# Spacing out the indirect row gathers of the attention stage on the GpSimd queue

A Trainium2 kernel in raw Bass, reviewed for correctness before it was run.

## The reference

~~~python
import numpy as np
import jax
import jax.numpy as jnp
def _softmax(x, axis=-1):
    return jax.nn.softmax(x, axis=axis)
def _gelu(x):
    return jax.nn.gelu(x, approximate=True)
def _silu(x):
    return jax.nn.silu(x)
def _sigmoid(x):
    return jax.nn.sigmoid(x)
def _layernorm(x, axis=-1, eps=1e-05):
    m = jnp.mean(x, axis=axis, keepdims=True)
    v = jnp.var(x, axis=axis, keepdims=True)
    return (x - m) / jnp.sqrt(v + eps)
def _scatter_add(tgt, idx, src, axis=0):
    return tgt.at[idx].add(src)
def _segment_sum(src, seg, n):
    return jax.ops.segment_sum(src, seg, n)
kernel_name = 'mk_gnn_ffn_d1_gnn_r8_17f448'
def setup_inputs(seed: int=0):
    np.random.seed(seed)
    _w = jnp.asarray
    def _rec_inputs():
        import jax
        import jax.numpy as jnp
        _gk = jax.random.key(seed)
        x = -0.0003713 + 1 * jax.random.normal(jax.random.fold_in(_gk, 1), (6250, 256), jnp.float32)
        _s = jax.random.randint(jax.random.fold_in(_gk, 2), (100000,), 0, 6250, jnp.int32)
        _d = jax.random.randint(jax.random.fold_in(_gk, 3), (100000,), 0, 6250, jnp.int32)
        _loop = jnp.arange(6250, dtype=jnp.int32)
        src = jnp.concatenate([_s, _d, _loop])
        dst = jnp.concatenate([_d, _s, _loop])
        _o = jnp.argsort(dst, stable=True)
        src = src[_o]
        dst = dst[_o]
        edge_attr_64 = 0.000189758 + 1.00013 * jax.random.normal(jax.random.fold_in(_gk, 11), (206250, 64), jnp.float32)
        return (x, src, dst, edge_attr_64)
    x, src, dst, edge_attr_64 = _rec_inputs()
    def _L0_gnn_setup():
        import jax, jax.numpy as jnp
        import numpy as np
        N, E, HID, HEADS, EDIM = (6250, 100000, 256, 8, 64)
        C = HID // HEADS
        def _layernorm(x, g, b, eps=1e-05):
            mu = jnp.mean(x, axis=-1, keepdims=True)
            var = jnp.var(x, axis=-1, keepdims=True)
            return (x - mu) * jax.lax.rsqrt(var + eps) * g + b
        def _transformer_conv(x, edge_index, edge_attr, Wq, bq, Wk, bk, Wv, bv, We, Wskip, bskip, Wbeta):
            n = x.shape[0]
            src, dst = (edge_index[0], edge_index[1])
            q = (x @ Wq.T + bq).reshape(n, HEADS, C)
            k = (x @ Wk.T + bk).reshape(n, HEADS, C)
            v = (x @ Wv.T + bv).reshape(n, HEADS, C)
            e = (edge_attr @ We.T).reshape(-1, HEADS, C)
            k_e = k[src] + e
            v_e = v[src] + e
            alpha = jnp.sum(q[dst] * k_e, axis=-1) / np.sqrt(C)
            amax = jax.ops.segment_max(alpha, dst, num_segments=n)
            amax = jnp.where(jnp.isfinite(amax), amax, 0.0)
            ex = jnp.exp(alpha - amax[dst])
            denom = jax.ops.segment_sum(ex, dst, num_segments=n)
            alpha = ex / (denom[dst] + 1e-16)
            out = jax.ops.segment_sum(v_e * alpha[..., None], dst, num_segments=n)
            out = out.reshape(n, HEADS * C)
            x_r = x @ Wskip.T + bskip
            beta = jax.nn.sigmoid(jnp.concatenate([out, x_r, out - x_r], axis=-1) @ Wbeta.T)
            return beta * x_r + (1.0 - beta) * out
        key = jax.random.key(seed)
        ks = jax.random.split(key, 20)
        s_in = 1.0 / np.sqrt(HID)
        s_e = 1.0 / np.sqrt(EDIM)
        s_ff = 1.0 / np.sqrt(4 * HID)
        s_b = 1.0 / np.sqrt(3 * HID)
        return {'x': jax.random.normal(ks[0], (N, HID), jnp.float32), 'edge_index': jax.random.randint(ks[1], (2, E), 0, N, jnp.int32), 'edge_attr': jax.random.normal(ks[2], (E, EDIM), jnp.float32), 'Wq': jax.random.uniform(ks[3], (HID, HID), jnp.float32, -s_in, s_in), 'bq': jnp.zeros((HID,), jnp.float32), 'Wk': jax.random.uniform(ks[4], (HID, HID), jnp.float32, -s_in, s_in), 'bk': jnp.zeros((HID,), jnp.float32), 'Wv': jax.random.uniform(ks[5], (HID, HID), jnp.float32, -s_in, s_in), 'bv': jnp.zeros((HID,), jnp.float32), 'We': jax.random.uniform(ks[6], (HID, EDIM), jnp.float32, -s_e, s_e), 'Wskip': jax.random.uniform(ks[7], (HID, HID), jnp.float32, -s_in, s_in), 'bskip': jnp.zeros((HID,), jnp.float32), 'Wbeta': jax.random.uniform(ks[8], (1, 3 * HID), jnp.float32, -s_b, s_b), 'ln1_g': jnp.ones((HID,), jnp.float32), 'ln1_b': jnp.zeros((HID,), jnp.float32), 'ln2_g': jnp.ones((HID,), jnp.float32), 'ln2_b': jnp.zeros((HID,), jnp.float32), 'W1': jax.random.uniform(ks[9], (4 * HID, HID), jnp.float32, -s_in, s_in), 'b1': jnp.zeros((4 * HID,), jnp.float32), 'W2': jax.random.uniform(ks[10], (HID, 4 * HID), jnp.float32, -s_ff, s_ff), 'b2': jnp.zeros((HID,), jnp.float32)}
    _L0_gnn_all = _L0_gnn_setup()
    _L0_gnn_in = {k: v for k, v in _L0_gnn_all.items() if k in ('Wq', 'bq', 'Wk', 'bk', 'Wv', 'bv', 'We', 'Wskip', 'bskip', 'Wbeta', 'ln1_g', 'ln1_b', 'ln2_g', 'ln2_b', 'W1', 'b1', 'W2', 'b2')}
    del _L0_gnn_all
    def _L0_ffn_setup():
        import jax, jax.numpy as jnp
        import numpy as np
        B, A = (512, 8)
        IN, OUT = (256, 256)
        SH1, SH2 = (256, 128)
        EH1, EH2 = (128, 64)
        E, TOPK = (4, 2)
        def _shared_mlp(x, W1, b1, W2, b2, W3, b3):
            h = jax.nn.relu(x @ W1 + b1)
            h = jax.nn.relu(h @ W2 + b2)
            return h @ W3 + b3
        def _experts_mlp(x, eW1, eb1, eW2, eb2, eW3, eb3):
            h = jax.nn.relu(jnp.einsum('baf,efh->ebah', x, eW1) + eb1[:, None, None, :])
            h = jax.nn.relu(jnp.einsum('ebah,ehg->ebag', h, eW2) + eb2[:, None, None, :])
            o = jnp.einsum('ebag,ego->ebao', h, eW3) + eb3[:, None, None, :]
            return jnp.moveaxis(o, 0, -1)
        key = jax.random.key(seed)
        ks = jax.random.split(key, 16)
        s = 0.05
        return {'x': jax.random.normal(ks[0], (B, A, IN), jnp.float32), 'sW1': jax.random.normal(ks[1], (IN, SH1), jnp.float32) * s, 'sb1': jnp.zeros((SH1,), jnp.float32), 'sW2': jax.random.normal(ks[2], (SH1, SH2), jnp.float32) * s, 'sb2': jnp.zeros((SH2,), jnp.float32), 'sW3': jax.random.normal(ks[3], (SH2, OUT), jnp.float32) * s, 'sb3': jnp.zeros((OUT,), jnp.float32), 'eW1': jax.random.normal(ks[4], (E, IN, EH1), jnp.float32) * s, 'eb1': jnp.zeros((E, EH1), jnp.float32), 'eW2': jax.random.normal(ks[5], (E, EH1, EH2), jnp.float32) * s, 'eb2': jnp.zeros((E, EH2), jnp.float32), 'eW3': jax.random.normal(ks[6], (E, EH2, OUT), jnp.float32) * s, 'eb3': jnp.zeros((E, OUT), jnp.float32), 'gW': jax.random.normal(ks[7], (IN, E), jnp.float32) * s, 'gb': jnp.zeros((E,), jnp.float32)}
    _L0_ffn_all = _L0_ffn_setup()
    _L0_ffn_in = {k: v for k, v in _L0_ffn_all.items() if k in ('sW1', 'sb1', 'sW2', 'sb2', 'sW3', 'sb3', 'eW1', 'eb1', 'eW2', 'eb2', 'eW3', 'eb3', 'gW', 'gb')}
    del _L0_ffn_all
    return {'x': x, 'src': src, 'dst': dst, 'edge_attr_64': edge_attr_64, 'L0_gnn_Wq': _L0_gnn_in['Wq'], 'L0_gnn_bq': _L0_gnn_in['bq'], 'L0_gnn_Wk': _L0_gnn_in['Wk'], 'L0_gnn_bk': _L0_gnn_in['bk'], 'L0_gnn_Wv': _L0_gnn_in['Wv'], 'L0_gnn_bv': _L0_gnn_in['bv'], 'L0_gnn_We': _L0_gnn_in['We'], 'L0_gnn_Wskip': _L0_gnn_in['Wskip'], 'L0_gnn_bskip': _L0_gnn_in['bskip'], 'L0_gnn_Wbeta': _L0_gnn_in['Wbeta'], 'L0_gnn_ln1_g': _L0_gnn_in['ln1_g'], 'L0_gnn_ln1_b': _L0_gnn_in['ln1_b'], 'L0_gnn_ln2_g': _L0_gnn_in['ln2_g'], 'L0_gnn_ln2_b': _L0_gnn_in['ln2_b'], 'L0_gnn_W1': _L0_gnn_in['W1'], 'L0_gnn_b1': _L0_gnn_in['b1'], 'L0_gnn_W2': _L0_gnn_in['W2'], 'L0_gnn_b2': _L0_gnn_in['b2'], 'L0_ffn_sW1': _L0_ffn_in['sW1'], 'L0_ffn_sb1': _L0_ffn_in['sb1'], 'L0_ffn_sW2': _L0_ffn_in['sW2'], 'L0_ffn_sb2': _L0_ffn_in['sb2'], 'L0_ffn_sW3': _L0_ffn_in['sW3'], 'L0_ffn_sb3': _L0_ffn_in['sb3'], 'L0_ffn_eW1': _L0_ffn_in['eW1'], 'L0_ffn_eb1': _L0_ffn_in['eb1'], 'L0_ffn_eW2': _L0_ffn_in['eW2'], 'L0_ffn_eb2': _L0_ffn_in['eb2'], 'L0_ffn_eW3': _L0_ffn_in['eW3'], 'L0_ffn_eb3': _L0_ffn_in['eb3'], 'L0_ffn_gW': _L0_ffn_in['gW'], 'L0_ffn_gb': _L0_ffn_in['gb']}
def reference(x, src, dst, edge_attr_64, L0_gnn_Wq, L0_gnn_bq, L0_gnn_Wk, L0_gnn_bk, L0_gnn_Wv, L0_gnn_bv, L0_gnn_We, L0_gnn_Wskip, L0_gnn_bskip, L0_gnn_Wbeta, L0_gnn_ln1_g, L0_gnn_ln1_b, L0_gnn_ln2_g, L0_gnn_ln2_b, L0_gnn_W1, L0_gnn_b1, L0_gnn_W2, L0_gnn_b2, L0_ffn_sW1, L0_ffn_sb1, L0_ffn_sW2, L0_ffn_sb2, L0_ffn_sW3, L0_ffn_sb3, L0_ffn_eW1, L0_ffn_eb1, L0_ffn_eW2, L0_ffn_eb2, L0_ffn_eW3, L0_ffn_eb3, L0_ffn_gW, L0_ffn_gb):
    import jax
    import jax.numpy as jnp
    def _L0_gnn_ref(x, edge_index, edge_attr, Wq, bq, Wk, bk, Wv, bv, We, Wskip, bskip, Wbeta, ln1_g, ln1_b, ln2_g, ln2_b, W1, b1, W2, b2):
        import jax, jax.numpy as jnp
        import numpy as np
        N, E, HID, HEADS, EDIM = (6250, 100000, 256, 8, 64)
        C = HID // HEADS
        def _layernorm(x, g, b, eps=1e-05):
            mu = jnp.mean(x, axis=-1, keepdims=True)
            var = jnp.var(x, axis=-1, keepdims=True)
            return (x - mu) * jax.lax.rsqrt(var + eps) * g + b
        def _transformer_conv(x, edge_index, edge_attr, Wq, bq, Wk, bk, Wv, bv, We, Wskip, bskip, Wbeta):
            n = x.shape[0]
            src, dst = (edge_index[0], edge_index[1])
            q = (x @ Wq.T + bq).reshape(n, HEADS, C)
            k = (x @ Wk.T + bk).reshape(n, HEADS, C)
            v = (x @ Wv.T + bv).reshape(n, HEADS, C)
            e = (edge_attr @ We.T).reshape(-1, HEADS, C)
            k_e = k[src] + e
            v_e = v[src] + e
            alpha = jnp.sum(q[dst] * k_e, axis=-1) / np.sqrt(C)
            amax = jax.ops.segment_max(alpha, dst, num_segments=n)
            amax = jnp.where(jnp.isfinite(amax), amax, 0.0)
            ex = jnp.exp(alpha - amax[dst])
            denom = jax.ops.segment_sum(ex, dst, num_segments=n)
            alpha = ex / (denom[dst] + 1e-16)
            out = jax.ops.segment_sum(v_e * alpha[..., None], dst, num_segments=n)
            out = out.reshape(n, HEADS * C)
            x_r = x @ Wskip.T + bskip
            beta = jax.nn.sigmoid(jnp.concatenate([out, x_r, out - x_r], axis=-1) @ Wbeta.T)
            return beta * x_r + (1.0 - beta) * out
        h = _transformer_conv(x, edge_index, edge_attr, Wq, bq, Wk, bk, Wv, bv, We, Wskip, bskip, Wbeta)
        x = _layernorm(x + h, ln1_g, ln1_b)
        h = jax.nn.gelu(x @ W1.T + b1, approximate=False) @ W2.T + b2
        return _layernorm(x + h, ln2_g, ln2_b)
    def _L0_ffn_ref(x, sW1, sb1, sW2, sb2, sW3, sb3, eW1, eb1, eW2, eb2, eW3, eb3, gW, gb):
        import jax, jax.numpy as jnp
        import numpy as np
        B, A = (512, 8)
        IN, OUT = (256, 256)
        SH1, SH2 = (256, 128)
        EH1, EH2 = (128, 64)
        E, TOPK = (4, 2)
        def _shared_mlp(x, W1, b1, W2, b2, W3, b3):
            h = jax.nn.relu(x @ W1 + b1)
            h = jax.nn.relu(h @ W2 + b2)
            return h @ W3 + b3
        def _experts_mlp(x, eW1, eb1, eW2, eb2, eW3, eb3):
            h = jax.nn.relu(jnp.einsum('baf,efh->ebah', x, eW1) + eb1[:, None, None, :])
            h = jax.nn.relu(jnp.einsum('ebah,ehg->ebag', h, eW2) + eb2[:, None, None, :])
            o = jnp.einsum('ebag,ego->ebao', h, eW3) + eb3[:, None, None, :]
            return jnp.moveaxis(o, 0, -1)
        all_out = _experts_mlp(x, eW1, eb1, eW2, eb2, eW3, eb3)
        shared = _shared_mlp(x, sW1, sb1, sW2, sb2, sW3, sb3)
        gates = jax.nn.softmax(x @ gW + gb, axis=-1)
        topv, topi = jax.lax.top_k(gates, TOPK)
        topw = jax.nn.softmax(topv, axis=-1)
        sel = jnp.take_along_axis(all_out, topi[:, :, None, :], axis=-1)
        gated = jnp.sum(sel * topw[:, :, None, :], axis=-1)
        return shared + gated
    edge_index = jnp.stack([src, dst])
    x = x + _L0_gnn_ref(_layernorm(x, axis=-1), edge_index, edge_attr_64, L0_gnn_Wq, L0_gnn_bq, L0_gnn_Wk, L0_gnn_bk, L0_gnn_Wv, L0_gnn_bv, L0_gnn_We, L0_gnn_Wskip, L0_gnn_bskip, L0_gnn_Wbeta, L0_gnn_ln1_g, L0_gnn_ln1_b, L0_gnn_ln2_g, L0_gnn_ln2_b, L0_gnn_W1, L0_gnn_b1, L0_gnn_W2, L0_gnn_b2)
    x = x + _L0_ffn_ref(_layernorm(x, axis=-1)[None], L0_ffn_sW1, L0_ffn_sb1, L0_ffn_sW2, L0_ffn_sb2, L0_ffn_sW3, L0_ffn_sb3, L0_ffn_eW1, L0_ffn_eb1, L0_ffn_eW2, L0_ffn_eb2, L0_ffn_eW3, L0_ffn_eb3, L0_ffn_gW, L0_ffn_gb)[0]
    return x
_drawn_inputs = setup_inputs
def setup_inputs(seed=0):
    import zlib
    import numpy as np
    out = dict(_drawn_inputs(seed))
    spreads = {'L0_gnn_bq': (0.0, 0.8),
     'L0_gnn_bk': (0.0, 2.0),
     'L0_gnn_bv': (0.0, 0.276),
     'L0_gnn_bskip': (0.0, 0.317),
     'L0_gnn_ln1_g': (1.0, 0.2),
     'L0_gnn_ln1_b': (0.0, 0.1),
     'L0_gnn_ln2_g': (1.0, 0.2),
     'L0_gnn_ln2_b': (0.0, 0.1),
     'L0_gnn_b1': (0.0, 0.463),
     'L0_gnn_b2': (0.0, 0.1),
     'L0_ffn_sb1': (0.0, 0.772),
     'L0_ffn_sb2': (0.0, 0.373),
     'L0_ffn_sb3': (0.0, 0.1),
     'L0_ffn_eb1': (0.0, 2.0),
     'L0_ffn_eb2': (0.0, 0.8),
     'L0_ffn_eb3': (0.0, 0.1),
     'L0_ffn_gb': (0.0, 0.687)}
    factors = {'L0_gnn_Wk': 3.831}
    for name, (base, spread) in spreads.items():
        noise = np.random.default_rng([zlib.crc32(name.encode()), seed]).standard_normal(out[name].shape)
        drawn = base * np.exp(spread * noise) if base else spread * noise
        out[name] = jnp.asarray(drawn.astype(out[name].dtype))
    for name, factor in factors.items():
        out[name] = (out[name] * factor).astype(out[name].dtype)
    return out
~~~

## The kernel before

This version passed the check below.

Parts that the change does not touch are left out, as marked.

~~~python
from contextlib import ExitStack
import numpy as np
import concourse.bass as bass
from concourse import mybir
F32 = mybir.dt.float32
I32 = mybir.dt.int32
U32 = mybir.dt.uint32
ALU = mybir.AluOpType
ACT = mybir.ActivationFunctionType
AX = mybir.AxisListType
P = 128
BIG = 1.0e30
FLOOR = 1.0e29
LN_EPS = 1e-5
def mean_and_var(dve, ch, stats, mean, var, n):
    ch.step(dve.tensor_tensor(mean[:, :], stats[:, :, 1], stats[:, :, 4], ALU.subtract))
    ch.step(dve.tensor_tensor(var[:, :], mean[:, :], mean[:, :], ALU.mult))
    ch.step(dve.scalar_tensor_tensor(out=var[:, :], in0=var[:, :], scalar=n / 4.0, in1=stats[:, :, 2], op0=ALU.mult, op1=ALU.add))
    ch.step(dve.tensor_tensor(var[:, :], var[:, :], stats[:, :, 5], ALU.add))
    ch.step(dve.tensor_scalar(var[:, :], var[:, :], 1.0 / n, None, ALU.mult))
    ch.step(dve.tensor_tensor(mean[:, :], stats[:, :, 1], stats[:, :, 4], ALU.add))
    ch.step(dve.tensor_scalar(mean[:, :], mean[:, :], 0.5, None, ALU.mult))
def build(nc, a, out):
    N = out.shape[0]
    D = a["x"].shape[1]
    NP = a["x"].shape[0]
    NB = NP // P
    H = 8
    C = D // H
    DE = a["edge_attr"].shape[1]
    GN = P // H
    GB = P // GN
    NG = NB * GB
    T = a["tiles"]
    CH = T * P
    E = a["edges"]
    NCH = a["dst"].shape[0] // P
    KD = D // P
    CW = C + 1
    SCALE = 1.0 / float(np.sqrt(C))
    SLOTS = 4
    W7 = 7 if NB % 7 == 0 else 1
    N7 = NB // W7
    HID = a["W1T"].shape[1]
    KH = HID // P
    NE = a["gW"].shape[1]
    EH2 = a["eW2"].shape[2]
    ON = GN // 2
    NO = 2 * NG
    OW = CH // 2
    TO = T // 2
    HP = P // 2
    SW = OW + HP
    KB = SW // P
    HR = P // C
    assert T == 5 and KB * P == SW and DE == HP
    KV = 2 * D
    FP = KV + DE
    ZW = D + DE
    K3 = DE + GN
    BC = -(-(NO + 1) // P)
    SKIP = float(1 << 17)
    assert NP <= SKIP / 2
    xn_d = nc.dram_tensor("xn_rows", [NP, D], F32, kind="Internal").ap()
    kv_d = nc.dram_tensor("kv_rows", [NP, KV], F32, kind="Internal").ap()
    q_d = nc.dram_tensor("q_cols", [KD, P, NP + P], F32, kind="Internal").ap()
    src_d = nc.dram_tensor("src_front", [HP + a["src"].shape[0]], I32, kind="Internal").ap()
    bk_d = nc.dram_tensor("bk_row", [D], F32, kind="Internal").ap()
    bound_d = nc.dram_tensor("bounds", [BC * P], I32, kind="Internal").ap()
# ... lines 70 to 75 left out
    def sem(name):
        return top.enter_context(nc.semaphore(name))
# ... lines 78 to 84 left out
    with top:
        def sbt(stack, name, shape, dt=F32):
            return stack.enter_context(nc.sbuf_tensor(name, shape, dt))
        def pst(stack, name, shape, dt=F32):
            return stack.enter_context(nc.psum_tensor(name, shape, dt))
        ident = sbt(top, "ident", [P, P])
        U = sbt(top, "U", [P, NB, H * CW])
# ... lines 92 to 95 left out
        with mid:
# ... lines 97 to 105 left out
            with ExitStack() as s1:
# ... lines 107 to 156 left out
                WKT = 2
# ... lines 158 to 285 left out
                        dve.sem_inc(rowi_ready, 1)
                        dve.wait_ge(tiles_seen, NB)
                        mean_and_var(dve, ch, stats, mean, var, D)
                        dve.sem_inc(stats_done, 1)
                        def normalize(i):
                            if i >= 2:
                                dve.wait_ge(xn_stored[i % 2], 16 * (i // 2))
                                dve.wait_ge(tp_filled, WKT + (i - 1) * W7)
                            for j in range(W7):
                                m = i * W7 + j
                                dve.tensor_scalar(xs[i % 2][:, j, :], U[:, m, 0:D], mean[:, m:m + 1], rstd[:, m:m + 1],
                                                  ALU.subtract, ALU.mult).then_inc(xn_ready, 1)
                        def rows_out(i):
                            if i >= 2:
                                dve.wait_ge(kv_stored[i % 2], 16 * (i // 2))
                            for j in range(W7):
                                n = i * W7 + j
                                dve.wait_ge(kv_filled, n + 1)
                                dve.tensor_tensor(kvs[i % 2][:, j, :], pkv[n % 3][:, :], bkv[:, :], ALU.add).then_inc(kv_emptied, 1)
                        dve.wait_ge(rstd_done, 2)
                        normalize(0)
                        if N7 > 1:
                            normalize(1)
                        dve.wait_ge(rows_gathered, 16 * BC)
                        for c in range(BC):
                            ch.step(dve.tensor_scalar(hits2[:, :], drow[:, c, :], bval[:, c:c + 1], 0.0, ALU.is_lt, ALU.add,
                                                      accum_out=cnt2[:, c:c + 1]))
                        ch.step(dve.scalar_tensor_tensor(out=cnt[:, :], in0=cnt[:, :], scalar=float(P), in1=cnt2[:, :],
                                                         op0=ALU.mult, op1=ALU.add))
                        dve.tensor_copy(starti[:, :], cnt[:, :]).then_inc(start_ready, 1)
                        dve.wait_ge(bias_landed, 32)
                        for i in range(N7):
                            rows_out(i)
                            if i + 2 < N7:
                                normalize(i + 2)
                            if i == 0:
                                dve.wait_ge(bounds_landed, 32)
                                ch.step(dve.tensor_copy(srowf[:, :], srow[:, :]))
                                ch.step(dve.tensor_sub(lens[:, :], srowf[:, 1:NO + 1], srowf[:, 0:NO]))
                                ch.step(dve.tensor_reduce(mlen[:, :], lens[:, :], AX.X, ALU.max))
                                ch.step(dve.tensor_scalar(passes[:, :], mlen[:, :], 1.0, None, ALU.max))
                                ch.step(dve.tensor_scalar(offs[:, 0:NO], srowf[:, 0:NO], float(E), None, ALU.min))
                                ch.step(dve.tensor_copy(browf[:, :], brow[:, :]))
                                ch.step(dve.tensor_sub(lenb[:, 0:NO], browf[:, 1:NO + 1], browf[:, 0:NO]))
                                ch.step(dve.tensor_scalar(lenb[:, 0:NO], lenb[:, 0:NO], SKIP, None, ALU.mult))
                    @block.scalar
                    def _(act):
                        ch = Chain(act, "act1")
                        act.wait_ge(wv_landed, 16)
                        for f in range(KD):
                            act.wait_ge(tp_filled, f + 1)
                            act.activation(Wkv[:, f, 0:D], tp[f % 2][:, 0:D], ACT.Copy).then_inc(tp_emptied, 1)
                        act.wait_ge(stats_done, 1)
                        act.activation(lnv[:, :], var[:, :], ACT.Ln, bias=epsc[:, 0:1]).then_inc(rstd_done, 1)
                        act.wait_ge(rstd_done, 1)
                        act.activation(rstd[:, :], lnv[:, :], ACT.Exp, scale=-0.5).then_inc(rstd_done, 1)
                        ch.step(act.mul(bqs[:, :], bq[:, :], SCALE))
                        def transposed(i, j):
                            n = WKT + i * W7 + j
                            act.wait_ge(tp_filled, n + 1)
                            act.activation(xT[i % 2][:, :, j * P:(j + 1) * P], tp[n % 2][:, 0:KD * P].rearrange(
                                "p (k n) -> p k n", n=P), ACT.Copy).then_inc(tp_emptied, 1)
                        for j in range(W7):
                            transposed(0, j)
                        for i in range(N7):
                            if i >= 2:
                                act.wait_ge(q_stored[i % 2], 16 * (i // 2 + (i % 2 == 0)))
                            for n, (h0, w) in enumerate(q_steps):
                                for c in range(KD):
                                    k = i * Q7 + n * KD + c
                                    act.wait_ge(q_filled, k + 1)
                                    act.activation(qs[i % 2][:, c, h0 * P:(h0 + w) * P], pq[k % 2][:, 0:w * P],
                                                   ACT.Identity, bias=bqs[:, c:c + 1], scale=SCALE).then_inc(q_emptied, 1)
                            if i + 1 < N7:
                                for j in range(W7):
                                    transposed(i + 1, j)
                    @block.tensor
                    def _(pe):
                        pe.wait_ge(consts_ready, 2)
                        pe.wait_ge(wq_landed, 48)
                        for f in range(KD):
                            for o in range(KD):
                                t = pe.transpose(tp[f % 2][:, o * P:(o + 1) * P], Wk[:, o, f * P:(f + 1) * P], ident[:, :])
                            t.then_inc(tp_filled, 1)
                        def transpose_rows(i, j):
                            n = WKT + i * W7 + j
                            pe.wait_ge(xn_ready, i * W7 + j + 1)
                            pe.wait_ge(tp_emptied, n - 1)
                            for c in range(KD):
                                t = pe.transpose(tp[n % 2][:, c * P:(c + 1) * P], xs[i % 2][:, j, c * P:(c + 1) * P], ident[:, :])
                            t.then_inc(tp_filled, 1)
                        def project_rows(i, j):
                            n = i * W7 + j
                            if n >= 3:
                                pe.wait_ge(kv_emptied, n - 2)
                            for f in range(KD):
                                m = pe.matmul(pkv[n % 3][:, :], xT[i % 2][:, f, j * P:(j + 1) * P], Wkv[:, f, :],
                                              start=(f == 0), stop=(f == KD - 1))
                            m.then_inc(kv_filled, 1)
                        for j in range(W7):
                            transpose_rows(0, j)
                        for i in range(N7):
                            for n, (h0, w) in enumerate(q_steps):
                                pe.wait_ge(tp_emptied, WKT + i * W7 + h0 + w)
                                for c in range(KD):
                                    k = i * Q7 + n * KD + c
                                    if k >= 2:
                                        pe.wait_ge(q_emptied, k - 1)
                                    for f in range(KD):
                                        m = pe.matmul(pq[k % 2][:, 0:w * P], WqT[:, f, c * P:(c + 1) * P],
                                                      xT[i % 2][:, f, h0 * P:(h0 + w) * P], start=(f == 0), stop=(f == KD - 1))
                                    m.then_inc(q_filled, 1)
                            for j in range(W7):
                                project_rows(i, j)
                                if i + 1 < N7:
                                    transpose_rows(i + 1, j)
            with ExitStack() as s2:
                F = [sbt(s2, f"F{i}", [P, T, FP]) for i in range(SLOTS)]
                F3 = [sbt(s2, f"F3{i}", [P, CH]) for i in range(SLOTS)]
                srci = [sbt(s2, f"srci{i}", [P, 2 * KB], I32) for i in range(GB)]
                srcg = [sbt(s2, f"srcg{i}", [P, 2 * KB], I32) for i in range(GB)]
                FT = [sbt(s2, f"FT{i}", [P, KD, CH]) for i in range(2)]
                qb = [sbt(s2, f"qb{i}", [P, KD, HP]) for i in range(2)]
                qh = [sbt(s2, f"qh{i}", [P, KD, HP // ON, KD, C]) for i in range(2)]
                Pw = sbt(s2, "Pw", [P, SW])
                PT = sbt(s2, "PT", [P, KB, P])
                Zs = sbt(s2, "Zs", [P, ZW])
                outT = sbt(s2, "outT", [P, KD, 2, HP])
                zeaT = sbt(s2, "zeaT", [P, HR, 2, HP])
                nM = sbt(s2, "nM", [P, NB, GB])
                nMo = sbt(s2, "nMo", [P, GB])
                nMn = sbt(s2, "nMn", [P, GB])
                nmx = sbt(s2, "nmx", [P, GB])
                dM = sbt(s2, "dM", [P, GB])
                corr = sbt(s2, "corr", [P, GB])
                lsum = sbt(s2, "lsum", [P, GB])
                cdiag = sbt(s2, "cdiag", [P, GB, GN])
                ldiag = sbt(s2, "ldiag", [P, GB, GN])
                We = sbt(s2, "We", [P, KD, DE])
                Utmp = sbt(s2, "Utmp", [P, H, CW])
                ring = [pst(s2, f"ring{i}", [P, 4 * P]) for i in range(2)]
                pS = pst(s2, "pS", [P, 4 * P])
                pPT = pst(s2, "pPT", [P, 4 * P])
                pZ = pst(s2, "pZ", [P, 4 * P])
                pZv = pst(s2, "pZv", [P, 4 * P])
                pZe = pst(s2, "pZe", [P, 4 * P])
                pM = pst(s2, "pM", [P, 4 * P])
                HB = GB // 2
                PAIRS = [(t, min(t + 2, T)) for t in range(0, T, 2)]
                RB = len(PAIRS) * GB
                RING0 = 2 * len(PAIRS)
                assert RB % 2 == 0 and GB == 2 * SLOTS and len(PAIRS) == KB
                we_landed = sem("we_landed")
                qb_landed = [sem(f"qb_landed{i}") for i in range(2)]
                qh_ready = [sem(f"qh_ready{i}") for i in range(2)]
                idx_landed = [sem(f"idx_landed{i}") for i in range(GB)]
                f3_landed = [sem(f"f3_landed{i}") for i in range(SLOTS)]
                gathered = [sem(f"gathered{i}") for i in range(SLOTS)]
                IDX, F3N, AHEAD = 32, 64, 6
                slot_free, idx_ready = sem("slot_free"), sem("idx_ready")
                ea_filled, ea_emptied, ea_turns = sem("ea_filled"), sem("ea_emptied"), sem("ea_turns")
                load_turns, gather_turns = sem("load_turns"), sem("gather_turns")
                neq_done, pass_ready = sem("neq_done"), sem("pass_ready")
                ring_filled, ring_emptied = sem("ring_filled"), sem("ring_emptied")
                g3_filled, g3_emptied = sem("g3_filled"), sem("g3_emptied")
                s_done, max_done, p_done = sem("s_done"), sem("max_done"), sem("p_done")
                pt_filled, pt_emptied = sem("pt_filled"), sem("pt_emptied")
                z_out, zt_filled, copied = sem("z_out"), sem("zt_filled"), sem("copied")
                dM_done, corr_done, cdiag_done, proj_done, merged = (
                    sem("dM_done"), sem("corr_done"), sem("cdiag_done"), sem("proj_done"), sem("merged"))
                blank, cut = sem("blank"), sem("cut")
                def long_loop(eng):
                    longest = eng.value_load(passes[0:1, 0:1], min_val=1, max_val=E)
                    return longest, eng.Fori(0, longest, OW)
                def blocks_done(eng, longest):
                    return eng.snap(((longest + (OW - 1)) // OW) * NB)
                with nc.Block() as block:
                    @block.sync
                    def _(sp):
                        src_t = src_d[HP:]
                        def load_indices(oa, ob, j):
                            s, done = srci[j % GB], idx_landed[j % GB]
                            sp.dma_start(s[:, 0:KB], src_t[bass.ds(oa, KB * P)].rearrange("(t p) -> p t", p=P)).then_inc(done, 16)
                            sp.dma_start(s[:, KB:2 * KB], src_d[bass.ds(ob, KB * P)].rearrange("(t p) -> p t", p=P)).then_inc(done, 16)
                        def load_edges(oa, ob, j):
                            s = j % SLOTS
                            for o, at in enumerate((oa, ob)):
                                cols = slice(o * OW, (o + 1) * OW)
                                sp.dma_start(F3[s][DE:K3, cols].bitcast(I32), a["dst"][bass.ds(at, OW)].partition_broadcast(GN)
                                             ).then_inc(f3_landed[s], 16)
                                sp.dma_start(F3[s][0:DE, cols], a["edge_attrT"][:, bass.ds(at, OW)]).then_inc(f3_landed[s], 16)
                        def load_q(half, first):
                            sp.dma_start(qb[half][:, :, :], q_v[:, :, bass.ds(first, HP)]).then_inc(qb_landed[half], 16)
                        def starts(first, n):
                            _, at = nc.values_load_multi_w_load_instructions(
                                offs[0:1, bass.ds(first, n)], engines=[mybir.EngineType.SP], min_val=0, max_val=E,
                                skip_runtime_bounds_check_because="clamped to E by the vector engine")
                            return at
                        at = starts(0, 2 * AHEAD)
                        for j in range(AHEAD):
                            load_indices(at[2 * j], at[2 * j + 1], j)
                        for i in range(2):
                            load_q(i, i * HP)
                        sp.dma_start(We[:, :, :], a["W3"].rearrange("(k p) f -> p k f", p=P)[:, :, 0:DE]).then_inc(we_landed, 16)
                        for j in range(2):
                            load_edges(at[2 * j], at[2 * j + 1], j)
                        longest, loop = long_loop(sp)
                        with loop as e0:
                            ps = e0 // OW
                            sp.wait_ge(pass_ready, ps + 1)
                            sp.sem_inc(load_turns, 1)
                            with sp.Fori(0, NB) as b:
                                it = sp.snap(ps * NB + b)
                                for j in range(GB):
                                    if j % HB == 0:
                                        at = starts(b * (2 * GB) + 2 * (j + 2), 2 * (HB + AHEAD - 2))
                                        sp.wait_ge(qh_ready[j // HB], it * KD + KD)
                                        sp.sem_inc(load_turns, 1)
                                        load_q(j // HB, (b + 1) * P + (j // HB) * HP)
                                    k = 2 * (j % HB)
                                    sp.wait_ge(slot_free, it * GB + (j + 3))
                                    sp.sem_inc(load_turns, 1)
                                    load_edges(at[k], at[k + 1], j + 2)
                                    k += 2 * (AHEAD - 2)
                                    load_indices(at[k], at[k + 1], j + AHEAD)
                            done = sp.snap(ps * NB + NB)
                            sp.wait_ge(idx_landed[AHEAD - 1], done * IDX + IDX)
                            sp.sem_inc(load_turns, 1)
                    @block.gpsimd
                    def _(pool):
                        def gather(j):
                            s = j % SLOTS
                            for t in range(T):
                                col = t if t < KB else t + 1
                                pool.indirect_dma_start(
                                    out=F[s][:, t, 0:KV], out_offset=None, in_=kv_d,
                                    in_offset=bass.IndirectOffsetOnAxis(ap=srcg[j % GB][:, col:col + 1], axis=0),
                                    bounds_check=NP - 1, oob_is_err=False,
                                ).then_inc(gathered[s], 16)
                        pool.wait_ge(blank, 12)
                        for j in range(2):
                            pool.wait_ge(idx_ready, j + 1)
                            gather(j)
                        longest, loop = long_loop(pool)
                        with loop as e0:
                            ps = e0 // OW
                            with pool.Fori(0, NB) as b:
                                it = pool.snap(ps * NB + b)
                                for j in range(GB):
                                    pool.wait_ge(slot_free, it * GB + (j + 3))
                                    pool.sem_inc(gather_turns, 1)
                                    pool.wait_ge(idx_ready, it * GB + (j + 3))
                                    pool.sem_inc(gather_turns, 1)
                                    gather(j + 2)
                    @block.vector
                    def _(dve):
                        ch = Chain(dve, "dve2")
                        dve.sem_inc(slot_free, SLOTS)
                        for o in range(2):
                            dve.memset(pS[o * HP:(o + 1) * HP, (1 - o) * OW:(1 - o) * OW + HP], -BIG).then_inc(blank, 1)
                        dve.memset(pZv[:, :], 0.0).then_inc(blank, 1)
                        for s in range(SLOTS):
                            dve.memset(F[s][:, :, 0:KV], 0.0).then_inc(blank, 1)
                        dve.memset(pZe[0:DE, :], 0.0).then_inc(blank, 1)
                        dve.memset(outT[:, :, :, :], 0.0).then_inc(blank, 1)
                        dve.memset(zeaT[:, :, :, :], 0.0).then_inc(blank, 1)
                        for i in range(2):
                            dve.memset(qh[i][:, :, :, :, :], 0.0).then_inc(blank, 1)
                        ch.step(dve.memset(cdiag[:, :, :], 0.0))
                        ch.step(dve.memset(ldiag[:, :, :], 0.0))
                        dve.sem_inc(cdiag_done, 1)
                        ch.step(dve.memset(nM[:, :, :], FLOOR))
                        ch.step(dve.tensor_scalar(offs[:, NO:NO + 2 * GB], offs[:, 0:2 * GB], float(OW), float(E), ALU.add, ALU.min))
                        ch.step(dve.tensor_scalar(lenb[:, NO:NO + 2 * GB], lenb[:, 0:2 * GB], -OW * SKIP, None, ALU.add))
                        dve.sem_inc(pass_ready, 1)
                        dve.wait_ge(blank, 12)
                        def join_indices(j, first, value):
                            dve.wait_ge(idx_landed[j], value)
                            for o in range(2):
                                w = slice(o * KB, (o + 1) * KB)
                                dve.scalar_tensor_tensor(out=srcg[j][:, w], in0=posb[:, w], scalar=lenb[:, first(o)], in1=srci[j][:, w],
                                                         op0=ALU.subtract, op1=ALU.max).then_inc(cut, 1)
                            cuts[0] += 2
                            dve.wait_ge(cut, cuts[1] + cuts[0])
                            dve.tensor_copy(srcg[j][HP:P, KB - 1:KB], srcg[j][HP:P, KB:KB + 1]).then_inc(idx_ready, 1)
                        cuts = [0, 0]
                        for j in range(AHEAD - 1):
                            join_indices(j, lambda o: slice(2 * j + o, 2 * j + o + 1), IDX)
                        CUT0 = cuts[0]
                        def neq(j, c, value):
                            dve.wait_ge(f3_landed[j], value)
                            dve.tensor_scalar(F3[j][DE:K3, :], F3[j][DE:K3, :].bitcast(I32), nid[DE:K3, c], None,
                                              ALU.not_equal).then_inc(neq_done, 1)
                        def maximum(j, value):
                            dve.wait_ge(s_done, value)
                            ch.step(dve.tensor_reduce(nmx[:, j:j + 1], pS[:, 0:SW], AX.X, ALU.max, negate=True))
                            dve.tensor_tensor(nMn[:, j:j + 1], nmx[:, j:j + 1], nMo[:, j:j + 1], ALU.min).then_inc(max_done, 1)
                        def pt_out(value):
                            dve.wait_ge(pt_filled, value)
                            dve.tensor_copy(PT[:, :, :], pPT[:, 0:SW].rearrange("p (t r) -> p t r", r=P)).then_inc(pt_emptied, 1)
                        def spread(half, value):
                            dve.wait_ge(qb_landed[half], value)
                            for c in range(KD):
                                dve.tensor_tensor(
                                    qh[half][:, c, :, c, :].rearrange("p x (h n) -> p x h n", n=ON),
                                    qb[half][:, c, :].rearrange("p (x n) -> p x n", n=ON)[:, :, None, :].to_broadcast([P, HP // ON, HR, ON]),
                                    hmask[:, None, :, None].to_broadcast([P, HP // ON, HR, ON]), ALU.mult).then_inc(qh_ready[half], 1)
                        def halves_out(half, value):
                            dve.wait_ge(zt_filled, value)
                            for h in range(HR):
                                rows = slice(h * C, (h + 1) * C)
                                dve.tensor_copy(outT[rows, :, half, :].rearrange("p c (x n) -> p c x n", n=ON),
                                                pZv[rows, :].rearrange("p (x c h n) -> p c x h n", c=KD, h=HR, n=ON)[:, :, :, h, :])
                            for c in range(KD):
                                m = dve.tensor_copy(zeaT[c * DE:(c + 1) * DE, :, half, :].rearrange("p h (x n) -> p x h n", n=ON),
                                                    pZe[0:DE, :].rearrange("p (x c h n) -> p c x h n", c=KD, h=HR, n=ON)[:, c, :, :, :])
                            m.then_inc(copied, 1)
                        def merge(block, value):
                            dve.wait_ge(proj_done, value)
                            Ub = U[:, block, :].rearrange("p a (h c) -> p (a h) c", c=CW)
                            ch.step(dve.tensor_tensor(Utmp[:, :, :], Ub,
                                                      pM[:, H * CW:H * CW + H][:, :, None].to_broadcast([P, H, CW]), ALU.mult))
                            ch.step(dve.tensor_tensor(Ub, Utmp[:, :, :],
                                                      pM[:, 0:H * CW].rearrange("p (h c) -> p h c", c=CW), ALU.add))
                            dve.sem_inc(merged, 1)
                        def diagonal(dst, col):
                            return dve.tensor_tensor(dst[:, :, :], col[:, :, None].to_broadcast([P, GB, GN]),
                                                     seln[:, None, :].to_broadcast([P, GB, GN]), ALU.mult)
                        for i in range(2):
                            spread(i, 16)
                        ch.step(dve.tensor_copy(nMo[:, :], nM[:, 0, :]))
                        for j in range(2):
                            neq(j, slice(j, j + 1), F3N)
                        maximum(0, 1)
                        pt_out(1)
                        base = ch.n
                        BATCH = GB + 5
                        longest, loop = long_loop(dve)
                        with loop as e0:
                            ps = e0 // OW
                            pbase = ps * (NB * BATCH + 4)
                            with dve.Fori(0, NB) as b:
                                it = dve.snap(ps * NB + b)
                                cut_i = dve.snap(it * (2 * GB))
                                nb = dve.snap((b + 1) % NB)
                                pb = dve.snap((b + (NB - 1)) % NB)
                                ch.base, ch.n = dve.snap(pbase + b * BATCH + base), 0
                                for j in range(GB):
                                    neq((j + 2) % SLOTS, bass.ds(b * GB + (j + 2), 1), it * (2 * F3N) + F3N * ((j + 2) // SLOTS + 1))
                                    if j == GB - 1:
                                        dve.wait_ge(p_done, it * GB + GB)
                                        ch.step(diagonal(ldiag, lsum))
                                        dve.wait_ge(max_done, it * GB + GB)
                                        dve.tensor_sub(dM[:, :], nMn[:, :], nMo[:, :]).then_inc(dM_done, 1)
                                        ch.step(dve.tensor_copy(nM[:, bass.ds(b, 1), :].rearrange("p a g -> p (a g)"), nMn[:, :]))
                                        dve.wait_ge(dM_done, it + 1)
                                        ch.step(dve.tensor_copy(nMo[:, :], nM[:, bass.ds(nb, 1), :].rearrange("p a g -> p (a g)")))
                                    n = j + AHEAD - 1
                                    cuts[0], cuts[1] = 2 * j + CUT0, cut_i
                                    join_indices(n % GB, lambda o: bass.ds(b * (2 * GB) + (2 * n + o), 1), it * IDX + IDX * (n // GB + 1))
                                    maximum((j + 1) % GB, it * GB + (j + 2))
                                    if j == 1:
                                        merge(bass.ds(pb, 1), it + 1)
                                    if j == 0:
                                        halves_out(1, it * GB + 1)
                                    if j == HB:
                                        halves_out(0, it * GB + (HB + 1))
                                    if j % HB == HB - 1:
                                        spread(j // HB, it * 16 + 32)
                                    pt_out(it * GB + (j + 2))
                                dve.wait_ge(corr_done, it + 1)
                                diagonal(cdiag, corr).then_inc(cdiag_done, 1)
                                assert ch.n == BATCH, ch.n
                            ch.base, ch.n = pbase + NB * BATCH + base, 0
                            ch.step(dve.tensor_scalar(offs[:, 0:NO], offs[:, 0:NO], float(OW), float(E), ALU.add, ALU.min))
                            ch.step(dve.tensor_scalar(offs[:, NO:NO + 2 * GB], offs[:, 0:2 * GB], float(OW), float(E), ALU.add, ALU.min))
                            ch.step(dve.tensor_scalar(lenb[:, 0:NO], lenb[:, 0:NO], -OW * SKIP, None, ALU.add))
                            ch.step(dve.tensor_scalar(lenb[:, NO:NO + 2 * GB], lenb[:, 0:2 * GB], -OW * SKIP, None, ALU.add))
                            dve.sem_inc(pass_ready, 1)
                        it = blocks_done(dve, longest)
                        ch = Chain(dve, "dve2e")
                        halves_out(1, it * GB + 1)
                        merge(slice(NB - 1, NB), it + 1)
                    @block.scalar
                    def _(act):
                        def ft_out(j, q, n, value):
                            t0, t1 = PAIRS[q]
                            w = (t1 - t0) * P
                            act.wait_ge(ring_filled, value)
# ... lines 675 to 851 left out
        with ExitStack() as s3:
            W = W7
# ... lines 854 to 903 left out
            NATS = 3
# ... lines 905 to 909 left out
            NPT = len(parts)
            assert NPT <= 2
            HIDN = NPT * (KH + KD + 1 + 2 * NE)
            NATN = W * (3 + NE)
# ... lines 914 to 1272 left out
def kernel(**inputs):
# ... lines 1274 to 1276 left out
    N, D = g["x"].shape
    E, DE = g["edge_attr_64"].shape
    NP = -(-N // P) * P
    tiles = -(-int(E * 16 * 1.1) // (N * P))
    CH = tiles * P
    EP = -(-(E + CH) // P) * P
# ... lines 1283 to 1310 left out
    for name, v in arrays.items():
        maps[f"in_{name}"] = np.ascontiguousarray(v)
        aps[name] = nc.dram_tensor(f"in_{name}", v.shape, mybir.dt.from_np(v.dtype), kind="ExternalInput").ap()
    aps["tiles"], aps["edges"] = tiles, E
    out = nc.dram_tensor("out_dram", (N, D), F32, kind="ExternalOutput").ap()
# ... lines 1316 to 1320 left out
~~~

## The change

The attention stage gathers key/value rows with five indirect DMAs per edge slot, all issued from GpSimd. The change puts a short memset of a scratch tile, `pause`, between consecutive gathers of a slot, so that they reach the DMA engines spaced apart and not as one burst. The scratch data is never read. Destinations, indices and semaphore counts of the gathers stay as they were.

~~~diff
--- before.py
+++ after.py
@@ -437,8 +437,9 @@
                 assert RB % 2 == 0 and GB == 2 * SLOTS and len(PAIRS) == KB
                 we_landed = sem("we_landed")
                 qb_landed = [sem(f"qb_landed{i}") for i in range(2)]
                 qh_ready = [sem(f"qh_ready{i}") for i in range(2)]
+                pause = sbt(s2, "pause", [P, 256])
                 idx_landed = [sem(f"idx_landed{i}") for i in range(GB)]
                 f3_landed = [sem(f"f3_landed{i}") for i in range(SLOTS)]
                 gathered = [sem(f"gathered{i}") for i in range(SLOTS)]
                 IDX, F3N, AHEAD = 32, 64, 6
@@ -515,8 +516,10 @@
                     def _(pool):
                         def gather(j):
                             s = j % SLOTS
                             for t in range(T):
+                                if t:
+                                    pool.memset(pause[:, :], 0.0)
                                 col = t if t < KB else t + 1
                                 pool.indirect_dma_start(
                                     out=F[s][:, t, 0:KV], out_offset=None, in_=kv_d,
                                     in_offset=bass.IndirectOffsetOnAxis(ap=srcg[j % GB][:, col:col + 1], axis=0),
~~~

## The check

The check is the build for the chip, then a run in the instruction-level simulator with its race detector on. The run must end, and the outputs must be finite and agree with the reference within bounds. The ways it can end:

A. it passes
B. a data race: two accesses to the same memory (SBUF, PSUM or DRAM) that nothing orders, a PSUM bank conflict among them
C. a semaphore race: a wait that different increments can meet, or an increment or clear that is not ordered with a wait and can change what the wait sees
D. deadlock or hang: instructions wait on each other for ever, whether the build finds the cycle, the simulator stops, or the run times out
E. NaN or inf turns up in an output or on the way
F. wrong values: finite, but they differ from the reference by more than the check allows
G. a read of memory that was never written or still holds another tile's data, or an access out of bounds
H. the build refuses the kernel: no space, an operand or instruction that the hardware rules do not allow, or a check of the builder such as low-precision accumulation
I. the chip stops the program with an error

## The review, before the run

**What is new.** There is one SBUF tensor, `pause = sbt(s2, "pause", [P, 256])`, and one instruction, `pool.memset(pause[:, :], 0.0)`, issued for t = 1..4. Each `gather` therefore issues four memsets. Two gathers run before the loop (8 memsets) and 49 × 8 = 392 run per pass (1568 memsets). Every memset writes the same 1 KiB on all 128 partitions.

**Space.** F takes 46,080 bytes per partition, F3 10,240, FT 10,240 and qh 8,192. With the smaller tiles s2 is near 88 KB, and `U` adds 51,744. One more KiB fits in the roughly 208 KiB available. `pause` is SBUF, which GpSimd may write, and F32 is aligned. No objection from the builder is expected.

**Semaphore counts.** The memset carries no `then_inc`, so `gathered[s]` still rises by 16 × 5 per gather. `slot_free`, `idx_ready` and `gather_turns` keep their counts. The first DMA of a gather still follows `pool.wait_ge(idx_ready, ...)` with no memset between them. No wait or increment moved.

**Deadlock.** The memset waits on nothing, and nothing waits on it. It only delays the Pool queue. Consumers already wait on `gathered`, so a slower gather stalls them and no more. Loop trip counts do not change.

**Values.** `pause` is never read. F, `srcg` and `kv_d` are separate tensors. `col` and the gather operands are unchanged. Nothing new can produce NaN or reach unwritten memory.

**Reuse of the address.** Bytes under `pause` may belong to s1 tiles earlier and s3 tiles later. On entry, Pool passes the block boundary and `pool.wait_ge(blank, 12)` before its first memset. The blank count checks out: 2 + 1 + 4 + 1 + 1 + 1 + 2 = 12. On exit, the last memset has no completion semaphore, so its order against s3 rests on the block's closing barrier. This is probably safe, but no new line proves it.

**Ordering of `pause` against itself.** This is the place that deserves the least trust. Memset t = 2 writes exactly the bytes memset t = 1 wrote. Between them stands only an `indirect_dma_start` with `.then_inc(gathered[s], 16)`, and Pool never waits on `gathered`. That increment reports the DMA, not the memset. Within one gather, no wait stands between the four writes. Across gathers, Pool waits on `slot_free` and `idx_ready`. Neither is raised by a memset, although DMA completions may reach `slot_free` indirectly.

The Trainium skill's GPSIMD page says that consecutive Pool instructions are no barrier and that completion gates only what waits on the instruction's semaphore. On the chip the result is benign, because each core rewrites its own 16 partitions with the same zero in its own order. A detector that works from semaphores does not consider that the bytes are equal.

The rest of the kernel shows what its author normally pays for on one engine:
- The discarded `hits2` output is rewritten each trip of `for c in range(BC)`, and every write is a `ch.step`.
- `nMo` is overwritten only after `dve.wait_ge(dM_done, it + 1)`, although its reader ran on the same engine.
- Partial overwrites of `qh` follow `dve.wait_ge(blank, 12)`, which waits on that same engine's memsets.

No visible part of the passing version has two overlapping writes from one compute engine without a wait, apart from PE accumulation. The new memset is the first. The case for a pass is that the detector may treat same-engine write-after-write as ordered by the queue; no visible line settles this.

**Port contention.** Pool memsets share an SBUF port pair with VectorE, which costs time but not correctness.

Chances: A 0.42, B 0.50, C 0.01, D 0.02, E 0.01, F 0.01, G 0.01, H 0.02, I 0.00.

Forecast: B

## The result

The version failed with a data race.

~~~text
RaceCondition: Single-core race (core 0)
WRITE(pause) without proper synchronization with prior op WRITE(pause) which is Pool instruction #117, but this WRITE is only synchronized with Pool instructions through #115.
Prior Instruction I-1854 :  PL Memset out=[dt.float32@pause_set:[[256, 128], [1, 256]]] mode=Const constant=0 
Current Instruction I-1858 :  PL Memset out=[dt.float32@pause_set:[[256, 128], [1, 256]]] mode=Const constant=0 
~~~

## The repair

A later version passed the same check. Against the failing version:

~~~diff
--- before.py
+++ after.py
@@ -402,18 +402,19 @@
             with ExitStack() as s2:
                 F = [sbt(s2, f"F{i}", [P, T, FP]) for i in range(SLOTS)]
                 F3 = [sbt(s2, f"F3{i}", [P, CH]) for i in range(SLOTS)]
                 srci = [sbt(s2, f"srci{i}", [P, 2 * KB], I32) for i in range(GB)]
                 srcg = [sbt(s2, f"srcg{i}", [P, 2 * KB], I32) for i in range(GB)]
                 FT = [sbt(s2, f"FT{i}", [P, KD, CH]) for i in range(2)]
                 qb = [sbt(s2, f"qb{i}", [P, KD, HP]) for i in range(2)]
                 qh = [sbt(s2, f"qh{i}", [P, KD, HP // ON, KD, C]) for i in range(2)]
                 Pw = sbt(s2, "Pw", [P, SW])
+                pause = sbt(s2, "pause", [P, 256])
                 PT = sbt(s2, "PT", [P, KB, P])
                 Zs = sbt(s2, "Zs", [P, ZW])
                 outT = sbt(s2, "outT", [P, KD, 2, HP])
                 zeaT = sbt(s2, "zeaT", [P, HR, 2, HP])
                 nM = sbt(s2, "nM", [P, NB, GB])
                 nMo = sbt(s2, "nMo", [P, GB])
                 nMn = sbt(s2, "nMn", [P, GB])
                 nmx = sbt(s2, "nmx", [P, GB])
                 dM = sbt(s2, "dM", [P, GB])
@@ -432,23 +433,23 @@
                 pM = pst(s2, "pM", [P, 4 * P])
                 HB = GB // 2
                 PAIRS = [(t, min(t + 2, T)) for t in range(0, T, 2)]
                 RB = len(PAIRS) * GB
                 RING0 = 2 * len(PAIRS)
                 assert RB % 2 == 0 and GB == 2 * SLOTS and len(PAIRS) == KB
                 we_landed = sem("we_landed")
                 qb_landed = [sem(f"qb_landed{i}") for i in range(2)]
                 qh_ready = [sem(f"qh_ready{i}") for i in range(2)]
-                pause = sbt(s2, "pause", [P, 256])
                 idx_landed = [sem(f"idx_landed{i}") for i in range(GB)]
                 f3_landed = [sem(f"f3_landed{i}") for i in range(SLOTS)]
                 gathered = [sem(f"gathered{i}") for i in range(SLOTS)]
                 IDX, F3N, AHEAD = 32, 64, 6
+                paused = sem("paused")
                 slot_free, idx_ready = sem("slot_free"), sem("idx_ready")
                 ea_filled, ea_emptied, ea_turns = sem("ea_filled"), sem("ea_emptied"), sem("ea_turns")
                 load_turns, gather_turns = sem("load_turns"), sem("gather_turns")
                 neq_done, pass_ready = sem("neq_done"), sem("pass_ready")
                 ring_filled, ring_emptied = sem("ring_filled"), sem("ring_emptied")
                 g3_filled, g3_emptied = sem("g3_filled"), sem("g3_emptied")
                 s_done, max_done, p_done = sem("s_done"), sem("max_done"), sem("p_done")
                 pt_filled, pt_emptied = sem("pt_filled"), sem("pt_emptied")
                 z_out, zt_filled, copied = sem("z_out"), sem("zt_filled"), sem("copied")
@@ -508,44 +509,46 @@
                                     sp.sem_inc(load_turns, 1)
                                     load_edges(at[k], at[k + 1], j + 2)
                                     k += 2 * (AHEAD - 2)
                                     load_indices(at[k], at[k + 1], j + AHEAD)
                             done = sp.snap(ps * NB + NB)
                             sp.wait_ge(idx_landed[AHEAD - 1], done * IDX + IDX)
                             sp.sem_inc(load_turns, 1)
                     @block.gpsimd
                     def _(pool):
-                        def gather(j):
+                        def gather(j, before):
                             s = j % SLOTS
                             for t in range(T):
                                 if t:
-                                    pool.memset(pause[:, :], 0.0)
+                                    pool.memset(pause[:, :], 0.0).then_inc(paused, 1)
+                                    pool.wait_ge(paused, before + t)
+                                    pool.sem_inc(gather_turns, 1)
                                 col = t if t < KB else t + 1
                                 pool.indirect_dma_start(
                                     out=F[s][:, t, 0:KV], out_offset=None, in_=kv_d,
                                     in_offset=bass.IndirectOffsetOnAxis(ap=srcg[j % GB][:, col:col + 1], axis=0),
                                     bounds_check=NP - 1, oob_is_err=False,
                                 ).then_inc(gathered[s], 16)
                         pool.wait_ge(blank, 12)
                         for j in range(2):
                             pool.wait_ge(idx_ready, j + 1)
-                            gather(j)
+                            gather(j, j * (T - 1))
                         longest, loop = long_loop(pool)
                         with loop as e0:
                             ps = e0 // OW
                             with pool.Fori(0, NB) as b:
                                 it = pool.snap(ps * NB + b)
                                 for j in range(GB):
                                     pool.wait_ge(slot_free, it * GB + (j + 3))
                                     pool.sem_inc(gather_turns, 1)
                                     pool.wait_ge(idx_ready, it * GB + (j + 3))
                                     pool.sem_inc(gather_turns, 1)
-                                    gather(j + 2)
+                                    gather(j + 2, it * (GB * (T - 1)) + (j + 2) * (T - 1))
                     @block.vector
                     def _(dve):
                         ch = Chain(dve, "dve2")
                         dve.sem_inc(slot_free, SLOTS)
                         for o in range(2):
                             dve.memset(pS[o * HP:(o + 1) * HP, (1 - o) * OW:(1 - o) * OW + HP], -BIG).then_inc(blank, 1)
                         dve.memset(pZv[:, :], 0.0).then_inc(blank, 1)
                         for s in range(SLOTS):
                             dve.memset(F[s][:, :, 0:KV], 0.0).then_inc(blank, 1)
~~~

## Which parts matter

Each of these was run through the same check:

- only the part of the repair at lines 411 to 411 (from `PT = sbt(s2, "PT", [P, KB, P])`) of the failing version: was refused by the build ("ValueError: Tensor name 'pause' already used (TensorDebugInfo(tensor_name='pause', format='NC', shape=VecI64([128, 256]))) /   line 1321, in kernel: build(nc, aps, out) /   line 442, in build: pause = sbt(s2, "pause", [P, 256])")
- only the part of the repair at lines 446 to 446 (from `slot_free, idx_ready = sem("slot_free"), sem("idx_ready")`) of the failing version: failed with a data race, as before
- the repair without its part at lines 441 to 441 (from `pause = sbt(s2, "pause", [P, 256])`) of the failing version: was refused by the build ("ValueError: Tensor name 'pause' already used (TensorDebugInfo(tensor_name='pause', format='NC', shape=VecI64([128, 256]))) /   line 1324, in kernel: build(nc, aps, out) /   line 442, in build: pause = sbt(s2, "pause", [P, 256])")
- the repair without its part at lines 521 to 521 (from `pool.memset(pause[:, :], 0.0)`) of the failing version: failed with a data race, as before

## Why

**The fault.** The added loop body issues, for t = 1 to 4, the line `pool.memset(pause[:, :], 0.0)`. Every one of these memsets writes all of the single scratch tensor `pause`. The instruction carries no `then_inc`, so it raises no semaphore on completion, and no visible Pool wait rests on that completion.

Two successive memsets of one `gather` have only an `indirect_dma_start` between them. Its `.then_inc(gathered[s], 16)` reports the DMA, not the memset, and the visible Pool code never waits on `gathered`. The Pool waits between gathers, on `slot_free` and `idx_ready`, are not raised by a memset either. Each memset thus overwrites the bytes of the one before it with no wait for that one's completion in between.

**The message.** Both instructions printed are Pool memsets of the whole `pause` tensor, a write against an earlier write. The earlier one is Pool instruction #117. The later one is known to follow Pool instructions only "through #115". The checker therefore does not count queue order on Pool as ordering, and no wait reaches #117. Which trips I-1854 and I-1858 belong to is not counted out here, and what established order up to #115 is not shown.

**What removes it.** The part at line 521 does:
- `pool.memset(pause[:, :], 0.0).then_inc(paused, 1)` gives the memset a completion signal.
- `pool.wait_ge(paused, before + t)` holds Pool until that memset is done, before the next DMA and so before the next memset.
- `pool.sem_inc(gather_turns, 1)` follows the wait, as it already did after the two waits in the loop.

The repair without its part at line 521 failed with the same race, so that part is necessary. Adding only `paused = sem("paused")` also raced as before; a semaphore that nobody raises or awaits orders nothing.

**The counts.** T − 1 = 4 memsets run per gather. The calls before the loop pass `j * (T - 1)`, that is 0 and 4. In the loop the gather's running number is it·8 + j + 2, and `it * (GB * (T - 1)) + (j + 2) * (T - 1)` is four times that. So `before + t` is exactly the number of memsets issued so far. The new parameter of `gather` and the two changed calls only carry this number.

**What has no part in it.** The repair also moves `pause = sbt(s2, "pause", [P, 256])` ahead of `PT`. The two runs that kept the new declaration without removing the old one were refused by the build, both times because both declarations of the name stood. That refusal is a matter of duplicate names and has nothing to do with the race. The wait alone, with the declaration left where it was, was not run, but nothing in the message involves the address.

**Cure or silence.** The repair is a cure of the ordering: a real wait on a real completion. It also means that the last memset of each gather is awaited before that gather's last DMA is issued.

**Not settled.** Whether the wait passes without the `sem_inc(gather_turns, 1)` behind it was not run. A smaller way out would be a separate column range of `pause` for every memset, but the tile would have to be reused across gathers, so a wait would still be needed somewhere (not run).

## On a chip

Probably only the checker objects: the Trainium skill's GPSIMD page says that core k owns partitions 16k to 16k+15 and that all cores pop the same instruction queue, so each core rewrites its own bytes with the same zero in its own order. Nothing ever reads `pause`, so even a reversed pair would leave the same contents. This rests on that page and the code; no chip run is shown.

## The review in hindsight

The review named both the fault and the letter. The deciding step was to ask what orders the new tensor against itself: "That increment reports the DMA, not the memset. Within one gather, no wait stands between the four writes." The message confirms it, as a write of `pause` against a write of `pause`, both on Pool.

The second good step was to separate harm from legality: "A detector that works from semaphores does not consider that the bytes are equal." It then looked to the passing version for how the kernel treats overwrites on one engine, with `hits2` and `nMo` as examples.

The margin was thin, 0.50 against 0.42. The doubt was whether same-engine write-after-write counts as ordered by the queue. The `hits2` line leaned against that: the output is discarded and rewritten each trip, each trip fills a different column of `cnt2`, and yet every write is a `ch.step`. That is a hint and no proof, so leaving the question open was fair. The space, blank and gather counts were right.

## What to carry to other kernels

When an instruction is added for its timing alone, treat its scratch output as a real buffer and ask what orders each write against the previous write of the same bytes. Queue order on Pool did not satisfy this race check for two writes of the same bytes, and a semaphore raised by a neighbouring DMA says nothing about a compute instruction beside it that the engine had neither waited for nor drained before it issued the DMA. Put the increment on the writing instruction, wait for it before the next write, and check the wait value against the number of writes issued over every loop, including those before the loop.
